# A change to a kernel

A Trainium2 kernel in Tile for eight cores. Each change is traced through the code before it is run; then its result is given, and at the end why.

## The inputs

From the reference program:

~~~python
kernel_name = 'mk_conv_seq_d1_conv_nchw512_364b45'
_drawn_inputs = setup_float32
def setup_float32(seed: int = 0):
    np.random.seed(seed)
    _w = jnp.asarray
    def _rec_inputs():
        import jax
        import jax.numpy as jnp
        _gk = jax.random.key(0)
        x = 7.22e-05 + 1 * jax.random.normal(jax.random.fold_in(_gk, 1), (16, 512, 32, 32), jnp.float32)
        return x
    x = _rec_inputs()
    def _L0_conv_setup():
        import jax, jax.numpy as jnp
        import numpy as np
        NUM_GROUPS = 32
        EPS = 1e-06
        def group_norm(x, gamma, beta):
            B, C, H, W = x.shape
            xg = x.reshape(B, NUM_GROUPS, C // NUM_GROUPS, H, W)
            mean = jnp.mean(xg, axis=(2, 3, 4), keepdims=True)
            var = jnp.var(xg, axis=(2, 3, 4), keepdims=True)
            xn = ((xg - mean) * jax.lax.rsqrt(var + EPS)).reshape(B, C, H, W)
            return xn * gamma[None, :, None, None] + beta[None, :, None, None]
        def conv1x1(x, w, b):
            return jnp.einsum('oc,bchw->bohw', w, x) + b[None, :, None, None]
        key = jax.random.key(0)
        ks = jax.random.split(key, 10)
        B, C, H, W = (16, 512, 32, 32)
        s = 1.0 / np.sqrt(C)
        inp = {'hidden_states': jax.random.normal(ks[0], (B, C, H, W), dtype=jnp.float32), 'norm_gamma': jnp.ones((C,), dtype=jnp.float32), 'norm_beta': jnp.zeros((C,), dtype=jnp.float32), 'wq': jax.random.normal(ks[1], (C, C), dtype=jnp.float32) * s, 'bq': jnp.zeros((C,), dtype=jnp.float32), 'wk': jax.random.normal(ks[2], (C, C), dtype=jnp.float32) * s, 'bk': jnp.zeros((C,), dtype=jnp.float32), 'wv': jax.random.normal(ks[3], (C, C), dtype=jnp.float32) * s, 'bv': jnp.zeros((C,), dtype=jnp.float32), 'wo': jax.random.normal(ks[4], (C, C), dtype=jnp.float32) * s, 'bo': jnp.zeros((C,), dtype=jnp.float32)}
        return inp
    _L0_conv_all = _L0_conv_setup()
    _L0_conv_in = {k: v for k, v in _L0_conv_all.items() if k in ('norm_gamma', 'norm_beta', 'wq', 'bq', 'wk', 'bk', 'wv', 'bv', 'wo', 'bo', )}
    del _L0_conv_all
    return {
        "x": x,
        "L0_conv_norm_gamma": _L0_conv_in["norm_gamma"],
        "L0_conv_norm_beta": _L0_conv_in["norm_beta"],
        "L0_conv_wq": _L0_conv_in["wq"],
        "L0_conv_bq": _L0_conv_in["bq"],
        "L0_conv_wk": _L0_conv_in["wk"],
        "L0_conv_bk": _L0_conv_in["bk"],
        "L0_conv_wv": _L0_conv_in["wv"],
        "L0_conv_bv": _L0_conv_in["bv"],
        "L0_conv_wo": _L0_conv_in["wo"],
        "L0_conv_bo": _L0_conv_in["bo"],
    }
def setup_float32(seed=0):
    import zlib
    import numpy as np
    out = dict(_drawn_inputs(seed))
    spreads = {'L0_conv_norm_gamma': (1.0, 0.2),
     'L0_conv_norm_beta': (0.0, 0.1),
     'L0_conv_bq': (0.0, 0.8),
     'L0_conv_bk': (0.0, 0.8),
     'L0_conv_bv': (0.0, 0.1),
     'L0_conv_bo': (0.0, 0.1)}
    factors = {}
    for name, (base, spread) in spreads.items():
        noise = np.random.default_rng([zlib.crc32(name.encode()), seed]).standard_normal(out[name].shape)
        drawn = base * np.exp(spread * noise) if base else spread * noise
        out[name] = jnp.asarray(drawn.astype(out[name].dtype))
    for name, factor in factors.items():
        out[name] = (out[name] * factor).astype(out[name].dtype)
    return out
def setup_inputs():
    return {k: jnp.asarray(v).astype(jnp.bfloat16) for k, v in setup_float32(0).items()}
~~~

## The kernel

This version passes the check below.

~~~python
from contextlib import ExitStack
import concourse.bass as bass
from concourse import mybir
from concourse.libnrt import PhysicalAddress, logical_to_physical_core_id, get_dma_mask_from_physical
from concourse.masks import make_identity
F32, BF16 = mybir.dt.float32, mybir.dt.bfloat16
ACT = mybir.ActivationFunctionType
ALU = mybir.AluOpType
AX = mybir.AxisListType
ET = mybir.EngineType
C, N, P = 512, 1024, 128
CT, JT = C // P, N // P
EPS = 1e-6
SWQ = ((0, 1), (0, 3), (1, 2), (2, 0), (2, 3), (3, 1))
SCALE = float(C) ** -0.5
def input_shard_spec():
    return {"x": (("core_a", "core_b", "hbm"), None, None, None)}
def arm_info(arm):
    base = arm.logical - arm.logical % 8
    phys = [logical_to_physical_core_id(base + r, arm.node_id_4) for r in range(8)]
    return arm.logical % 8, phys, PhysicalAddress.from_phys(phys[0], node_id=arm.node_id_4)
def popc(m):
    return bin(m).count("1")
def kernel(tc, ins, outs):
    nc = tc.nc
    x, out = ins["x"], outs[0]
    w = {k: ins["L0_conv_" + k] for k in ("norm_gamma", "norm_beta", "wq", "bq", "wk", "bk", "wv", "bv", "wo", "bo")}
    pid = nc.sync.partition_id()
    is0 = pid == 0
    o5 = out.rearrange("(r b) (t p) h w -> b t p r (h w)", b=2, p=P)
    with ExitStack() as st:
        const = st.enter_context(tc.tile_pool(name="const", bufs=1))
        big = st.enter_context(tc.tile_pool(name="big", bufs=1))
        small = st.enter_context(tc.tile_pool(name="small", bufs=3))
        pp = st.enter_context(tc.tile_pool(name="pp", bufs=4))
        otp = st.enter_context(tc.tile_pool(name="otp", bufs=4))
        psS = st.enter_context(tc.tile_pool(name="psS", bufs=3, space=bass.MemoryType.PSUM))
        psA = st.enter_context(tc.tile_pool(name="psA", bufs=2, space=bass.MemoryType.PSUM))
        xs = [const.tile([P, CT, N], BF16, name=f"x{b}") for b in range(2)]
        wqk = big.tile([P, 2, CT, C], BF16, name="wqk", tag="Pt", bufs=2)
        wvo = big.tile([P, 2, CT, C], BF16, name="wvo", tag="Pt", bufs=2)
        wos = otp.tile([64, C], BF16, name="wos", tag="ot")
        wall = const.tile([P, 8, CT, 64], BF16, name="wall")
        recs = [const.tile([P, CT, 7, 512], BF16, name=f"rec{i}") for i in range(3)]
        rech = const.tile([P, 2, CT, 7, 256], BF16, name="rech")
        cc = st.enter_context(tc.collective(replica_groups=[list(range(8))], shared_outs=[wall[:], rech[:]] + [r_[:] for r_ in recs], sems=20))
        st.enter_context(tc.manual_schedule(engines={ET.PE, ET.DVE, ET.Activation, ET.SP}))
        semi = iter(cc.sems)
        zt = const.tile([P, 256], BF16, name="zt")
        nc.vector.memset(zt[:], 0.0)
        def load_x(b, ts=range(CT)):
            for t in ts:
                nc.sync.dma_start(out=xs[b][:, t, :], in_=x[b, t * P:(t + 1) * P].rearrange("p h w -> p (h w)"))
        def wview(k, lo, n):
            return w[k].rearrange("(t p) c -> p t c", p=P)[:, lo:lo + n, :]
        load_x(0)
        for t in range(CT):
            for i, k in enumerate(("wq", "wk")):
                nc.sync.dma_start(out=wqk[:, i, t:t + 1, :], in_=wview(k, t, 1))
        vrow = const.tile([4 * CT, P], BF16, name="vrow")
        for n_, k in enumerate(("bq", "norm_gamma", "norm_beta", "bo")):
            nc.gpsimd.dma_start(out=vrow[n_ * CT:(n_ + 1) * CT, :], in_=w[k].rearrange("(t p) -> t p", p=P))
        bvb = otp.tile([P, C], BF16, name="bvb", tag="ot")
        nc.sync.dma_start(out=wos[:], in_=w["wo"][bass.ds(pid * 64, 64), :])
        nc.sync.dma_start(out=wvo[:, 0], in_=wview("wv", 0, 4))
        load_x(1)
        nc.sync.dma_start(out=wvo[:, 1], in_=wview("wo", 0, 4))
        nc.sync.dma_start(out=bvb[:], in_=w["bv"].rearrange("(o c) -> o c", o=1).to_broadcast([P, C]))
        ident = const.tile([P, P], BF16, name="ident")
        make_identity(nc, ident[:])
        grp = const.tile([P, P], F32, name="grp")
        nc.gpsimd.memset(grp[:], 1.0 / 16.0)
        g3 = grp[:].rearrange("p (g s) -> p g s", s=16)
        nc.gpsimd.affine_select(out=g3, in_=g3, pattern=[[-16, 8], [0, 16]], compare_op=ALU.is_ge, fill=0.0, base=0, channel_multiplier=1)
        nc.gpsimd.affine_select(out=g3, in_=g3, pattern=[[16, 8], [0, 16]], compare_op=ALU.is_ge, fill=0.0, base=15, channel_multiplier=-1)
        mhalf = const.tile([P, CT], F32, name="mhalf")
        nc.gpsimd.memset(mhalf[:], -0.5)
        def spin(n):
            warm = psA.tile([P, 256], F32, name="warm", tag="ps")
            for _ in range(n):
                nc.tensor.matmul(warm[:], lhsT=zt[:, :P], rhs=zt[:], start=True, stop=True)
        mt = [psS.tile([P, n, 512], F32, name=f"M{n}", tag="S") for n in (1, 1, 2)]
        mps = [mt[0][:, 0], mt[1][:, 0], mt[2][:, 0], mt[2][:, 1]]
        def do_M(ks, ms=range(CT)):
            for k in ks:
                for m in ms:
                    nc.tensor.matmul(mps[m], lhsT=wqk[:, 0, k, m * P:(m + 1) * P], rhs=wqk[:, 1, k, :], start=(k == 0), stop=(k == CT - 1))
        vec = const.tile([P, 4, CT], BF16, name="vec")
        wtmp = otp.tile([P, 2, CT, 64], BF16, name="wtmp", tag="ot")
        wosT, wmine = wtmp[:, 0], wtmp[:, 1]
        hs = big.tile([P, CT, N], BF16, name="h")
        gab = [None, None]
        def gn_stats(b):
            st2 = small.tile([P, CT + 1, 2], F32, name=f"st2{b}", bufs=1)
            bs = small.tile([P, CT, 2, 6], F32, name="bs", bufs=1)
            for t in range(CT):
                if b == 0 and t in (1, 3):
                    n, d = (N, 1) if t == 1 else (512, 4)
                    i = xs[b][:, t, N - n:]
                    nc.scalar.activation(out=hs[:, 0, :n], in_=i, func=ACT.Copy, scale=1.0 / N, accum_out=st2[:, d, 0:1])
                    nc.scalar.activation(out=hs[:, 1, :n], in_=i, func=ACT.Square, scale=float(N) ** -0.5, accum_out=st2[:, d, 1:2])
                    if t == 1:
                        continue
                for h_ in range(1 if b == 0 and t == 3 else 2):
                    nc.vector.bn_stats(out=bs[:, t, h_, :], in_=xs[b][:, t, h_ * 512:(h_ + 1) * 512])
                if b:
                    nc.vector.bn_aggr(out=st2[:, t, :], in_=bs[:, t])
            if b == 0:
                for t in (0, 2, 3):
                    nc.vector.bn_aggr(out=st2[:, t, :], in_=bs[:, t, :1 if t == 3 else 2])
            for t in (0, 2, 3) if b == 0 else range(CT):
                nc.vector.scalar_tensor_tensor(out=st2[:, t, 1:2], in0=st2[:, t, 0:1], scalar=st2[:, t, 0:1], in1=st2[:, t, 1:2], op0=ALU.mult, op1=ALU.add)
            if b == 0:
                nc.vector.scalar_tensor_tensor(out=st2[:, 3, :], in0=st2[:, 3, :], scalar=0.5, in1=st2[:, 4, :], op0=ALU.mult, op1=ALU.add)
            return st2
        def gn_coef(b, st2):
            gp = psA.tile([P, CT, 2], F32, name="gp", tag="ps")
            nc.tensor.matmul(gp[:], lhsT=grp[:], rhs=st2[:, :CT], start=True, stop=True)
            if b == 0:
                nc.tensor.transpose(vps[:], vrow[:], ident[:4 * CT, :4 * CT])
            var = small.tile([P, CT], F32, name="var", bufs=1)
            mean = small.tile([P, CT], F32, name="mean", bufs=1)
            nc.vector.tensor_copy(out=mean[:], in_=gp[:, :, 0])
            nc.vector.tensor_mul(out=var[:], in0=mean[:], in1=mean[:])
            nc.vector.scalar_tensor_tensor(out=var[:], in0=gp[:, :, 1], scalar=EPS, in1=var[:], op0=ALU.add, op1=ALU.subtract)
            rstd = small.tile([P, CT], F32, name="rstd", bufs=1)
            nc.vector.tensor_scalar(out=var[:], in0=var[:], scalar1=EPS, scalar2=None, op0=ALU.max)
            nc.gpsimd.tensor_tensor(out=rstd[:], in0=var[:], in1=mhalf[:], op=ALU.pow)
            if b == 0:
                nc.vector.tensor_copy(out=vec[:].rearrange("p a t -> p (a t)"), in_=vps[:])
            mg = small.tile([P, CT], F32, name="mg", bufs=1)
            nc.vector.tensor_mul(out=mg[:], in0=mean[:], in1=vec[:, 1, :])
            def fin():
                gn_fin(b, rstd, mg)
            return fin
        def gn_fin(b, rstd, mg):
            ga = small.tile([P, CT], F32, name=f"ga{b}", bufs=1)
            nc.vector.tensor_mul(out=ga[:], in0=rstd[:], in1=vec[:, 1, :])
            gb = small.tile([P, CT], F32, name=f"gb{b}", bufs=1)
            nc.vector.tensor_mul(out=gb[:], in0=rstd[:], in1=mg[:])
            nc.vector.tensor_sub(out=gb[:], in0=vec[:, 2, :], in1=gb[:])
            gab[b] = ga, gb
        def gn_apply(b, t, lo, hi, eng):
            ga, gb = gab[b]
            o, i = hs[:, t, lo:hi], xs[b][:, t, lo:hi]
            if eng is nc.scalar:
                eng.activation(out=o, in_=i, func=ACT.Identity, scale=ga[:, t:t + 1], bias=gb[:, t:t + 1])
            else:
                eng.tensor_scalar(out=o, in0=i, scalar1=ga[:, t:t + 1], scalar2=gb[:, t:t + 1], op0=ALU.mult, op1=ALU.add)
        msb = const.tile([P, CT, C], BF16, name="msb")
        spin(28)
        st20 = gn_stats(0)
        do_M((0,))
        do_M((1,), (0, 1))
        vps = psA.tile([P, 4 * CT], BF16, name="vps", tag="ps")
        fin0 = gn_coef(0, st20)
        do_M((1,), (2, 3))
        do_M((2, 3))
        fin0()
        def m_evac(m, c0, e):
            e(out=msb[:, m, c0:c0 + 256], in_=mps[m][:, c0:c0 + 256])
        for m in range(CT):
            m_evac(m, 0, nc.scalar.copy)
        for m in (0, 1):
            m_evac(m, 256, nc.scalar.copy)
        wbp = psA.tile([P, CT], F32, name="wbp", tag="ps")
        for m in range(CT):
            for k in range(CT):
                nc.tensor.matmul(wbp[:, m:m + 1], lhsT=wqk[:, 1, k, m * P:(m + 1) * P], rhs=vec[:, 0, k:k + 1], start=(k == 0), stop=(k == CT - 1))
        wb = const.tile([P, CT], F32, name="wb")
        for lo in (0, 512):
            for t in range(CT):
                gn_apply(0, t, lo, lo + 512, nc.gpsimd if t == 3 else nc.vector)
                if (lo, t) == (0, 2):
                    for m in (2, 3):
                        m_evac(m, 256, nc.vector.tensor_copy)
            if lo == 0:
                nc.vector.tensor_scalar(out=wb[:], in0=wbp[:], scalar1=SCALE, scalar2=None, op0=ALU.mult)
        def do_wosT():
            tpw = psS.tile([P, CT, 64], BF16, name="tpw", tag="S")
            for k in range(CT):
                nc.tensor.transpose(tpw[:, k, :], wos[:, k * P:(k + 1) * P], ident[:64, :64])
            nc.scalar.copy(out=wosT, in_=tpw[:])
        def do_W():
            wp = psA.tile([P, CT, 64], F32, name="wp", tag="ps")
            for m in range(CT):
                for k in range(CT):
                    nc.tensor.matmul(wp[:, m, :], lhsT=wvo[:, 0, k, m * P:(m + 1) * P], rhs=wosT[:, k, :], start=(k == 0), stop=(k == CT - 1))
            nc.vector.tensor_copy(out=wmine, in_=wp[:])
            sem = next(semi)
            inc = cc.remote_dma_broadcast_einops(wall[:], wmine, remote_sem=sem, repeat="R p t f -> S p R t f")
            cc.wait_inc(sem, inc, acquire=[wall[:]])
        st, Pts, prs, norms, pend = {}, {}, {}, [], []
        def pop(n=1):
            for _ in range(n):
                if pend:
                    pend.pop(0)()
        def flush(n=4):
            for _ in range(n):
                if norms:
                    norms.pop(0)()
        turn = [0]
        def acc():
            turn[0] += 1
            if turn[0] % 3:
                return psA.tile([P, 512], F32, name="ps")
            return psS.tile([P, 512], F32, name="acc", tag="S")
        def do_T(b):
            T = st["T"] = big.tile([P, CT, 2, 512], BF16, name="T")
            for ih in range(2):
                for m in range(CT):
                    ps = acc()
                    for k in range(CT):
                        nc.tensor.matmul(ps[:], lhsT=msb[:, k, m * P:(m + 1) * P], rhs=hs[:, k, ih * 512:(ih + 1) * 512], start=(k == 0), stop=(k == CT - 1))
                    o, i = T[:, m, ih], ps[:]
                    if (b, ih) != (1, 1):
                        o = o.rearrange("p (t a r) -> p a t r", t=4, a=4)
                        i = i.rearrange("p (a t r) -> p a t r", a=4, t=4)
                    nc.scalar.activation(out=o, in_=i, func=ACT.Identity, bias=wb[:, m:m + 1], scale=SCALE)
                    pop()
                    if (b, ih, m) == (0, 0, 0):
                        do_wosT()
                    if (b, ih, m) == (0, 0, 2):
                        do_W()
                        st["gn1"] = gn_stats(1)
        bo2 = const.tile([P, CT], F32, name="bo2")
        def do_bo2():
            for t in range(CT):
                wo_t = wvo[:, 1, t, :]
                nc.vector.scalar_tensor_tensor(out=wo_t, in0=wo_t, scalar=1.0, in1=bvb[:], op0=ALU.mult, op1=ALU.mult, accum_out=bo2[:, t:t + 1])
            nc.vector.tensor_add(out=bo2[:], in0=bo2[:], in1=vec[:, 3, :])
        def do_V(b):
            V = st["V"] = big.tile([P, JT, C], BF16, name="V")
            for j in range(JT):
                ps = acc()
                for k in range(CT):
                    nc.tensor.matmul(ps[:].rearrange("p (r f) -> p r f", r=8), lhsT=hs[:, k, j * P:(j + 1) * P], rhs=wall[:, :, k, :], start=(k == 0), stop=(k == CT - 1))
                if b == 0 and j == 0:
                    nc.vector.tensor_copy(out=V[:, j, :], in_=ps[:])
                else:
                    nc.scalar.copy(out=V[:, j, :], in_=ps[:])
                pop()
                if b == 0 and j == 5:
                    do_bo2()
        def s_tile(T, ih, it, post):
            S = psS.tile([P, N], F32, name="S")
            nm = small.tile([P, 1], F32, name="nm")
            last = post is None and it == 3
            for jh in range(2):
                for k in range(CT):
                    nc.tensor.matmul(S[:, jh * 512:(jh + 1) * 512], lhsT=T[:, k, ih, it * P:(it + 1) * P], rhs=hs[:, k, jh * 512:(jh + 1) * 512], start=(k == 0), stop=(k == CT - 1))
            nc.vector.tensor_reduce(out=nm[:], in_=S[:], axis=AX.X, op=ALU.max, negate=True)
            pr = pp.tile([P, N], BF16, name="pr")
            ls = small.tile([P, 1], F32, name="ls")
            nc.scalar.activation(out=pr[:], in_=S[:], func=ACT.Exp, bias=nm[:], scale=1.0, accum_out=ls[:])
            def norm():
                rl = small.tile([P, 1], F32, name="rl")
                nc.vector.reciprocal(out=rl[:], in_=ls[:])
                if last:
                    dg = small.tile([P, P], BF16, name="dg", bufs=1)
                    nc.vector.tensor_scalar(out=dg[:], in0=ident[:], scalar1=rl[:], scalar2=None, op0=ALU.mult)
                    st["dg"] = dg
                    return
                nc.vector.tensor_scalar(out=pr[:], in0=pr[:], scalar1=rl[:], scalar2=None, op0=ALU.mult)
            if post is not None:
                flush()
            norms.append(norm)
            if post is None:
                prs[ih, it] = pr
            else:
                pend.append(lambda: (flush() if it == 3 else None, post(pr, it)))
        def do_S0(b, ih):
            Pt = big.tile([P, 4, JT, 4, 32], BF16, name="Pt", bufs=2)
            PT = Pts[b, ih] = big.tile([P, 4, JT, P], BF16, name="PT", bufs=2)
            def post(pr, it):
                nc.vector.transpose(out=Pt[:, :, :, it, :].rearrange("p b j r -> p j b r"), in_=pr[:].rearrange("p (j b c) -> p j b c", j=JT, b=4))
                if it == 3:
                    for a in range(4):
                        for b_ in range(4):
                            dst, src = PT[32 * b_:32 * b_ + 32, a], Pt[32 * a:32 * a + 32, b_]
                            if a == b_:
                                (nc.vector if b else nc.gpsimd).tensor_copy(out=dst.rearrange("p j (t r) -> p j t r", t=4), in_=src)
                                continue
                            eng = nc.gpsimd if b and (a, b_) in SWQ else nc.sync
                            eng.dma_start(out=dst.rearrange("p j r -> p (j r)"), in_=src.rearrange("p j t r -> p (j t r)"))
            for it in range(4):
                s_tile(st["T"], ih, it, post)
                if (b, ih, it) == (0, 0, 0):
                    fin = gn_coef(1, st["gn1"])
                if (b, ih, it) == (0, 0, 2):
                    fin()
        done, nsent = next(semi), [0]
        def send(dsts, ots, m_list, b, osl):
            sem = next(semi)
            nsent[0] += b * len(dsts)
            last = b == 1 and osl.stop == N and m_list[-1] == CT - 1
            for arm in tc.SwitchCoreId([ET.Pool]):
                r, phys, pa = arm_info(arm)
                if r == 0:
                    cc.wait_entry_barrier(synchronizes=[wall[:]])
                    tot = sum(popc(get_dma_mask_from_physical(p_, phys[0])) for p_ in phys[1:]) * len(dsts)
                    cc.wait_inc(sem, tot, acquire=dsts)
                else:
                    mask = get_dma_mask_from_physical(phys[r], phys[0])
                    for d, o in zip(dsts, ots):
                        cc.remote_dma(d[:, r - 1], o, remote_sem=sem, pid=pa.pnc, routing_id=pa.rid, dma_engine_mask=mask, local_sem=done if b else None)
                    if last:
                        cc.wait_inc(done, popc(mask) * nsent[0], acquire_for_writing=[st["ol"][:]], block_collective=True)
            stores.append((dsts, ots, m_list, b, osl))
            if not pend:
                flush_stores()
        stores = []
        def flush_stores():
            while stores:
                store(*stores.pop(0))
        def store(dsts, ots, m_list, b, osl):
            for d, o, m in zip(dsts, ots, m_list):
                nc.sync.dma_start(out=o5[b, m, :, 0, osl], in_=o, cond=is0, cond_hint=True)
                nc.sync.dma_start(out=o5[b, m, :, 1:8, osl], in_=d, cond=is0, cond_hint=True)
        def do_U(b, ih, ms, group, h_=None, mid=None):
            V, PT = st["V"], Pts[b, ih]
            half = h_ is not None
            c0, n_ = (h_ * 256, 256) if half else (0, 512)
            i0 = ih * 512 + c0
            dsts, ots, ml = [], [], []
            for m in ms:
                ps = acc()
                for j in range(JT):
                    lhsT = V[:, j, m * P:(m + 1) * P]
                    if (b, ih) != (1, 1):
                        nc.tensor.matmul(ps[:, :n_].rearrange("p (a f) -> p a f", f=P), lhsT=lhsT, rhs=PT[:, c0 // P:(c0 + n_) // P, j, :], start=(j == 0), stop=(j == JT - 1))
                    else:
                        nc.tensor.matmul(ps[:, :n_], lhsT=lhsT, rhs=PT[:, j, c0:c0 + n_], start=(j == 0), stop=(j == JT - 1))
                        if mid and j == 3:
                            mid()
                pop(3 if m == 1 else 1)
                ot = otp.tile([P, 512], BF16, name="ot") if (b, ih) == (0, 0) else st["ol"][:, ih * b, m, c0:]
                nc.vector.scalar_tensor_tensor(out=ot[:, :n_], in0=ps[:, :n_], scalar=bo2[:, m:m + 1], in1=xs[b][:, m, i0:i0 + n_], op0=ALU.add, op1=ALU.add)
                dsts.append(rech[:, h_, m] if (b, ih) == (1, 1) else recs[b * 2 + ih][:, m, :, c0:c0 + n_])
                ots.append(ot[:, :n_])
                ml.append(m)
                if len(dsts) == group:
                    send(dsts, ots, ml, b, slice(i0, i0 + n_))
                    dsts, ots, ml = [], [], []
        def tp(ih, it):
            if it >= 2:
                for j0, e in ((0, nc.vector.tensor_copy), (4, nc.scalar.copy)):
                    t_ = psS.tile([P, 4, P], F32 if it == 3 else BF16, name="tp", tag="S") if it == 3 or j0 == 0 else psA.tile([P, 4, P], BF16, name="tp", tag="ps")
                    for j in range(4):
                        blk = prs[ih, it][:, (j0 + j) * P:(j0 + j + 1) * P]
                        if it == 3:
                            nc.tensor.matmul(t_[:, j, :], lhsT=blk, rhs=st["dg"][:], start=True, stop=True)
                        else:
                            nc.tensor.transpose(t_[:, j, :], blk, ident[:])
                    e(out=Pts[1, ih][:, j0:j0 + 4, it * P:(it + 1) * P], in_=t_[:])
                return
            t_ = psS.tile([P, JT, P], BF16, name="tp", tag="S")
            for j in range(JT):
                nc.tensor.transpose(t_[:, j, :], prs[ih, it][:, j * P:(j + 1) * P], ident[:])
            nc.vector.tensor_copy(out=Pts[1, ih][:, :, it * P:(it + 1) * P], in_=t_[:])
        def do_S1(ih, it):
            s_tile(st["T"], ih, it, None)
        do_T(0)
        do_S0(0, 0)
        do_V(0)
        do_S0(0, 1)
        for t in range(CT):
            gn_apply(1, t, 0, N, nc.scalar)
        do_U(0, 0, range(4), 2)
        do_T(1)
        st["ol"] = big.tile([P, 1, CT, 512], BF16, name="ol0", tag="Pt", bufs=2)
        do_U(0, 1, range(4), 2)
        do_S0(1, 0)
        do_V(1)
        st["ol"] = big.tile([P, 2, CT, 512], BF16, name="ol", tag="Pt", bufs=2)
        do_S1(1, 0)
        do_S1(1, 1)
        do_U(1, 0, (0,), 1, 0)
        flush(1)
        do_U(1, 0, (0,), 1, 1)
        PN = Pts[1, 1] = big.tile([P, JT, 512], BF16, name="PT", tag="PT", bufs=2)
        Pt2 = big.tile([P, 2, 4, JT, 32], BF16, name="Pt2", tag="Pt", bufs=2)
        def tr(it, na):
            sl = Pt2[:, it % 2]
            nc.vector.transpose(out=sl.rearrange("p b j r -> p j b r"), in_=prs[1, it][:].rearrange("p (j b c) -> p j b c", j=JT, b=4))
            for n, (a, b_) in enumerate((a, b_) for a in range(4) for b_ in range(4)):
                copy = nc.scalar.copy if n < na else nc.gpsimd.tensor_copy
                copy(out=PN[32 * b_:32 * b_ + 32, :, it * P + 32 * a:it * P + 32 * a + 32], in_=sl[32 * a:32 * a + 32, b_])
        tr(0, 10)
        do_U(1, 0, (1,), 1, 0)
        do_U(1, 0, (1,), 1, 1)
        flush()
        tr(1, 10)
        do_U(1, 0, (2,), 1)
        do_U(1, 0, (3,), 1)
        do_S1(1, 2)
        do_U(1, 1, (0,), 1, 0)
        flush()
        do_S1(1, 3)
        do_U(1, 1, (1, 2), 1, 0)
        flush()
        tp(1, 2)
        do_U(1, 1, (3,), 1, 0, lambda: tp(1, 3))
        do_U(1, 1, range(4), 1, 1)
~~~

## The check

Each version is built for the chip and then run in the instruction-level simulator with its race detector on. The run must end, and the outputs must be finite and agree with the reference within bounds. A version can fail by a data race, a semaphore race, a deadlock, NaN or inf, wrong values, a read of memory that it has not written, or a refusal by the build. The simulator fills memory that was never written with NaN and refuses most reads of bytes that still belong to an earlier tile. Tile gives a tile its slot at its first write; tiles of one tag take their slots in the order in which the code first writes them, while other ready work may be reordered; a deadlock over slots is found when the kernel is built. The race detector takes semaphore waits and drains, with what follows from them, as order. Queue order serves between TensorE's matmuls and transposes, except in the row-tile case below; on another engine it does not order a compute instruction's write after an earlier compute instruction's read, whatever the distance. It also counts as data races, when nothing orders them, two engines on one PSUM bank and 32-partition quadrant, reads included; two matmuls from different row tiles of one tiling mode into one bank and quadrant; and two Pool instructions in which different Q7 cores both read or both write the same 16 partitions, the cores being counted from each operand's start partition. A wait on an engine's compute instruction covers its earlier compute instructions. Most reads of SBUF or PSUM bytes last written under another tensor's name are refused, padding included.

## Change 1, to the kernel above

~~~diff
--- before.py
+++ after.py
@@ -75,6 +75,8 @@
         nc.gpsimd.affine_select(out=g3, in_=g3, pattern=[[16, 8], [0, 16]], compare_op=ALU.is_ge, fill=0.0, base=15, channel_multiplier=-1)
         mhalf = const.tile([P, CT], F32, name="mhalf")
         nc.gpsimd.memset(mhalf[:], -0.5)
+        one = const.tile([P, 1], F32, name="one")
+        nc.gpsimd.memset(one[:], 1.0)
         def spin(n):
             warm = psA.tile([P, 256], F32, name="warm", tag="ps")
             for _ in range(n):
@@ -242,7 +244,7 @@
                 pop()
                 if b == 0 and j == 5:
                     do_bo2()
-        def s_tile(T, ih, it, post):
+        def s_tile(T, ih, it, post, early=False):
             S = psS.tile([P, N], F32, name="S")
             nm = small.tile([P, 1], F32, name="nm")
             last = post is None and it == 3
@@ -264,7 +266,12 @@
                 nc.vector.tensor_scalar(out=pr[:], in0=pr[:], scalar1=rl[:], scalar2=None, op0=ALU.mult)
             if post is not None:
                 flush()
-            norms.append(norm)
+            if early and it < 3:
+                rl = small.tile([P, 1], F32, name="rl")
+                nc.gpsimd.tensor_tensor(out=rl[:], in0=one[:], in1=ls[:], op=ALU.divide)
+                nc.gpsimd.tensor_scalar(out=pr[:], in0=pr[:], scalar1=rl[:], scalar2=None, op0=ALU.mult)
+            else:
+                norms.append(norm)
             if post is None:
                 prs[ih, it] = pr
             else:
@@ -284,7 +291,9 @@
                             eng = nc.gpsimd if b and (a, b_) in SWQ else nc.sync
                             eng.dma_start(out=dst.rearrange("p j r -> p (j r)"), in_=src.rearrange("p j t r -> p (j t r)"))
             for it in range(4):
-                s_tile(st["T"], ih, it, post)
+                if b and it == 2:
+                    pop()
+                s_tile(st["T"], ih, it, post, bool(b))
                 if (b, ih, it) == (0, 0, 0):
                     fin = gn_coef(1, st["gn1"])
                 if (b, ih, it) == (0, 0, 2):
@@ -373,32 +382,30 @@
         do_S0(1, 0)
         do_V(1)
         st["ol"] = big.tile([P, 2, CT, 512], BF16, name="ol", tag="Pt", bufs=2)
-        do_S1(1, 0)
-        do_S1(1, 1)
-        do_U(1, 0, (0,), 1, 0)
-        flush(1)
-        do_U(1, 0, (0,), 1, 1)
         PN = Pts[1, 1] = big.tile([P, JT, 512], BF16, name="PT", tag="PT", bufs=2)
         Pt2 = big.tile([P, 2, 4, JT, 32], BF16, name="Pt2", tag="Pt", bufs=2)
-        def tr(it, na):
+        def tr(it, engs):
+            flush(1)
             sl = Pt2[:, it % 2]
             nc.vector.transpose(out=sl.rearrange("p b j r -> p j b r"), in_=prs[1, it][:].rearrange("p (j b c) -> p j b c", j=JT, b=4))
-            for n, (a, b_) in enumerate((a, b_) for a in range(4) for b_ in range(4)):
-                copy = nc.scalar.copy if n < na else nc.gpsimd.tensor_copy
-                copy(out=PN[32 * b_:32 * b_ + 32, :, it * P + 32 * a:it * P + 32 * a + 32], in_=sl[32 * a:32 * a + 32, b_])
-        tr(0, 10)
-        do_U(1, 0, (1,), 1, 0)
-        do_U(1, 0, (1,), 1, 1)
-        flush()
-        tr(1, 10)
+            copies = {"v": nc.vector.tensor_copy, "a": nc.scalar.copy, "p": nc.gpsimd.tensor_copy}
+            for n, e in enumerate(engs):
+                a, b_ = n // 4, n % 4
+                copies[e](out=PN[32 * b_:32 * b_ + 32, :, it * P + 32 * a:it * P + 32 * a + 32], in_=sl[32 * a:32 * a + 32, b_])
+        do_S1(1, 0)
+        do_U(1, 0, (0,), 1)
+        tr(0, "apapapapapapapap")
+        do_S1(1, 1)
+        do_U(1, 0, (1,), 1)
+        tr(1, "vavavavapapapapa")
+        do_S1(1, 2)
         do_U(1, 0, (2,), 1)
-        do_U(1, 0, (3,), 1)
-        do_S1(1, 2)
+        do_U(1, 0, (3,), 1, 0)
+        tr(2, "vavavavaaaaaaaaa")
+        do_U(1, 0, (3,), 1, 1)
         do_U(1, 1, (0,), 1, 0)
-        flush()
         do_S1(1, 3)
         do_U(1, 1, (1, 2), 1, 0)
         flush()
-        tp(1, 2)
         do_U(1, 1, (3,), 1, 0, lambda: tp(1, 3))
         do_U(1, 1, range(4), 1, 1)
~~~

### Trace

1. The diff, hunk by hunk.
 - `one`: new const tile [P,1] F32, Pool memset to 1.0.
 - `s_tile`: new parameter `early=False`.
 - With `early and it < 3`, Pool makes `rl` (tag `rl`, 3 slots) by divide and scales `pr` in place. Otherwise `norms.append(norm)`.
 - `do_S0`: for b=1, `pop()` before it=2, and `early=bool(b)`.
 - Tail: `PN` and `Pt2` are created before `do_S1(1, 0)`; `tr` takes an engine string and calls `flush(1)`; S1, U and tr interleave; `tr(2)` replaces `tp(1,2)`; the `do_U(1,0)` split changes.

2. Does `one` fit? Const bytes per partition: xs 16384, wall 4096, recs 3×28672=86016, rech 28672, zt 512, vrow 256, ident 256, grp 512, msb 4096, and mhalf, vec, wb, bo2 at 32 each = 128. That is 140928. Big: Pt 16384, h 8192, T 8192, V 8192, PT 16384 = 57344. pp 8192, otp 4096. Sum 210560. Small: two st2 at 64, bs 192, var, mean, rstd, mg, ga0, ga1, gb0, gb1 at 32 = 256, nm, ls, rl 3×3×32=288, dg 256, total 1120. That makes 211680, and `one` adds 32: 211712. The Trainium skill's SBUF page gives about 208 KiB usable, 212992. The new tile fits by about 1280 bytes.

3. Are the new Pool operands legal? `one`, `ls`, `rl` and `pr` are all in SBUF, and `S` in PSUM is not touched. `tensor_scalar` with a [P,1] F32 pointer is the form `gn_apply` uses on Pool. `tensor_tensor` on [P,1] F32 with `ALU.divide` differs from the existing `pow` only in the operator. Whether Pool takes divide is not stated by the Trainium skill; this remains a small build risk. `one` is written by its memset and `ls` by the Exp `accum_out` before the divide.

4. Is each `pr` normalised exactly once in S0(1,0)? For it=0,1,2 Pool does it and no norm is queued. For it=3 `early and it < 3` is false, so `norm` is queued, and the pend lambda flushes before `post`. Earlier norms are gone: S0(0,1) has its four posts popped in U(0,0), one at m=0 and three at m=1, and the it=3 post flushes. So the `pop()` at it=2 takes post(0) of this S0. Its DVE transpose reads `pr` after Pool's write, a dependence Tile tracks. At the end pend holds posts 1, 2, 3, and `do_V(1)` offers eight pops. Counts match.

5. Can the slots form a cycle? `rl` first writes run it=0,1,2 on Pool, then the it=3 `rl` on DVE in slot 0, freed by Pool's it=0 scaling. That scaling depends only on exp 0. The fourth `ls` on ACT waits for Pool's it=0 divide. Pool on core 0 may first sit in `cc.wait_inc` for the U(0,1) sends, but the other cores send without needing core 0's later work. That is delay, no cycle. `pr` has four slots; S1's prs take slots freed by posts 0..3, all issued on DVE before S1.

6. Do Pool's cores clash? The divide and scaling run over 128 partitions from 0, so core k holds 16k..16k+15, while the `tr` copies start at 32a and 32b_, where core 0 takes the first 16. Are those kinds ordered? The post(2) transpose on DVE waits for Pool's last scaling; the `tr(0)` transpose comes later on DVE, and Pool's copies wait for it. A wait on an engine's compute instruction covers its earlier compute instructions, so the chain holds. In the other direction, the b=0 diagonal Pool copies feed `PT`, read by U(0,1) on PE; S0(1,0)'s matmuls follow on PE, then Exp, then the divide. Ordered. Among themselves, `tr` copies give core 0 the same first half of every 32-block in reads and in writes.

7. `tr` lengths and coverage. "apapapapapapapap" is eight pairs, 16. "vavavavapapapapa" is four "va" and four "pa", 16. "vavavavaaaaaaaaa" is "vavavava" and eight a's, 16. n=0 gives (0,0), n=6 gives (1,2), n=15 gives (3,3), so all 4×4 blocks are written. The formula `n // 4, n % 4` matches the old pair order. DVE copies such as (0,2), source partitions 0–31 to 64–95, have one input, so the two-input quadrant rule on the Trainium skill's VectorE page does not apply.

8. Norms in the tail. S1(1,0) queues norm 0; `tr(0)` flushes it before its transpose. The same holds for 1 and 2. S1(1,3) queues norm 3, and `flush()` makes `dg` before `tp(1,3)`. Every `prs[1,it]` is set before its `tr`. Is `PN` complete at its reads? U(1,1,h0) reads columns 0:256, it 0 and 1, both written. h1 reads 256:512: it=2 from `tr(2)`, it=3 from `tp(1,3)` called inside U(1,1,(3,)) at j=3. It is complete, and T for (1,1) remains unpermuted, so `tr(2)` has the same column order as `tr(0)`.

9. `Pt2` reuse: `tr(2)` uses slice 0 again. Its DVE transpose must follow the ACT and Pool copies of `tr(0)`, accesses of the same tile that Tile orders. On core 0 those copies may stand behind a receive wait, again finite.

10. Tags `Pt` and `PT`. First writes: Pt(0,1), ol0, Pt(1,0), `ol`, `Pt2`. `ol` is first written in U(1,0,(0,)), `Pt2` in `tr(0)` afterwards: the same order as before. The early post(0) writes Pt(1,0) sooner, but after ol0 and with Pt(0,1) consumed by U(0,0)'s posts. `PN` takes Pts[0,1]'s slot, last read in U(0,1). `ol` over ol0 comes one S1 earlier; no deleted line carried a wait for ol0's sends, whose source reads belong to Tile's release of ol0.

11. Semaphores. `done` 1, W 1, U(0,0) 2, U(0,1) 2, U(1,0) 1+1+1+1+1=5, U(1,1) 1+2+1+4=8: 19 of 20. `nsent` ends at 13, one per b=1 `remote_dma`, and the final wait is `popc(mask) * nsent[0]`, so it adapts. Core 0's `tot` is computed per send. Halves (3,0) and (3,1) land in disjoint columns of `recs[2]` and of `ol`, and the store slices are 0:256 and 256:512. `last` holds only for U(1,1) m=3 h1.

12. PSUM: S and acc share three two-bank `psS` slots, with two one-bank `psA` slots. At the `mid` call the open `ps` holds at most one `psS` slot, and `tp(1,3)` needs two, freed by evacuations earlier on DVE and ACT. The evacuation of `ps` follows the `tp` copies on DVE, and PE reaches `ps`'s end without it. No cycle, and no bank is shared.

13. Forecast: no ordering, coverage or count fault was found. The riskiest new access is Pool's in-place scaling of `pr` beside the later 32-partition Pool copies; it closes through the DVE transposes, `nc.vector.transpose(out=sl...`, that separate them. What remains is the acceptance of Pool divide and the narrow SBUF margin. A pass is expected.

Verdict before the run: it passes the check (chance of passing: 80 in 100).

### Result

The version was refused by the build.

~~~text
AssertionError: tensor_tensor on nc.gpsimd: divide with in0 dt.float32, in1 dt.float32 and out dt.float32 has no Pool-engine datapath: with a floating-point out the Pool engine runs only pow, or add, subtract and mult on floating-point inputs (neuron-cc: NCC_IBIR766 "the Pool engine only supports pow/add/subtract/mult for float TensorTensor", or NCC_IXCG966 / NCC_IXCG083 when in0 is a 32- or 64-bit integer); use nc.vector.tensor_tensor
~~~

## Trying a fix

Step 3 of the trace found this risk: the only `ALU.divide` is the new line in `s_tile`, whose `one`, `ls` and `rl` are the message's three float32 operands. Pool accepts pow, so `ls` to the power -1 supplies the same reciprocal there, in the form `gn_coef` already uses.

~~~diff
--- before.py
+++ after.py
@@ -76,6 +76,6 @@
         mhalf = const.tile([P, CT], F32, name="mhalf")
         nc.gpsimd.memset(mhalf[:], -0.5)
-        one = const.tile([P, 1], F32, name="one")
-        nc.gpsimd.memset(one[:], 1.0)
+        mone = const.tile([P, 1], F32, name="mone")
+        nc.gpsimd.memset(mone[:], -1.0)
         def spin(n):
             warm = psA.tile([P, 256], F32, name="warm", tag="ps")
@@ -269,5 +269,5 @@
             if early and it < 3:
                 rl = small.tile([P, 1], F32, name="rl")
-                nc.gpsimd.tensor_tensor(out=rl[:], in0=one[:], in1=ls[:], op=ALU.divide)
+                nc.gpsimd.tensor_tensor(out=rl[:], in0=ls[:], in1=mone[:], op=ALU.pow)
                 nc.gpsimd.tensor_scalar(out=pr[:], in0=pr[:], scalar1=rl[:], scalar2=None, op0=ALU.mult)
             else:
~~~

The base `ls` is a sum of exponentials whose maximum term is 1, so it is positive and its power -1 is finite. The exponent tile takes the place of `one`: tile count, space, engines, semaphores and dependences stay as traced. The remaining risk is a fault that the early refusal hid, in Pool core order or in the interleaved tail; the retraced order shows none, so a pass is likelier. Chance of passing: 77 in 100.

The patched version passed the check.

The run confirms that the build accepts the pow form and that the whole changed version passes; it was not run on a chip. The patch cures the fault for the check and gives up nothing of the change: the reciprocal and the scaling of `pr` stay on Pool. `nc.vector.reciprocal`, as in `norm()`, would also avoid the refused operator, at the price of moving the reciprocal to DVE; that form was not run in this place.

## Why change 1 failed

The deciding rule is the build's own: Pool's `tensor_tensor` with a floating-point output has a short list of operators, and the operands' memory and dtype do not widen it. Before the change nothing depended on the missing operator: `norm()` took the reciprocal on DVE, and `gn_coef` used Pool only for pow.

On a chip. The build refuses this version, so no program exists and nothing reaches a chip.

The trace in hindsight. Step 3 stood on the right line and wrote that it "differs from the existing `pow` only in the operator", then left the operator as "a small build risk". The operator was the whole question. Step 13 carried the doubt forward and still expected a pass.

The printed code held a hint: the only Pool `tensor_tensor` is `op=ALU.pow` against the specially built constant `mhalf`, while the reciprocal in `norm()` sits on DVE. That pattern suggests a restricted operator set, though the list itself appears only in the message.

Step 5 also misread the sends: it has Pool on core 0 sit "in `cc.wait_inc`", and step 9 speaks of a "receive wait" on core 0. That call only declares a count and holds no engine there; the one with `block_collective=True`, in the arms of the other cores, runs as a Pool wait. No fault followed from this. The counts in steps 7 and 11 hold on recount: 16 blocks per `tr`, 19 semaphores, `nsent` 13. The patched version's pass bears out the rest of the forecast.

To carry over. When a change puts a float `tensor_tensor` on Pool, check the operator itself against pow, add, subtract and mult, besides the memory and dtypes of its operands; a divide there is refused, and a reciprocal can be written as pow with an exponent of -1.0.
